# A change to a kernel

A Trainium2 kernel in raw Bass. Each change is traced through the code before it is run; then its result is given, and at the end why.

## The inputs

From the reference program:

~~~python
kernel_name = 'mk_gnn_resnorm_d2_gnn_r8_ac1039'
_drawn_inputs = setup_inputs
def setup_inputs(seed: int=0):
    np.random.seed(seed)
    _w = jnp.asarray
    def _rec_inputs():
        import jax
        import jax.numpy as jnp
        _gk = jax.random.key(seed)
        x = -0.0009044 + 1 * jax.random.normal(jax.random.fold_in(_gk, 1), (12500, 32), jnp.float32)
        src = jax.random.randint(jax.random.fold_in(_gk, 2), (400000,), 0, 12500, jnp.int32)
        dst = jax.random.randint(jax.random.fold_in(_gk, 3), (400000,), 0, 12500, jnp.int32)
        _o = jnp.argsort(dst, stable=True)
        src = src[_o]
        dst = dst[_o]
        edge_attr_32 = -9.77346e-05 + 0.999888 * jax.random.normal(jax.random.fold_in(_gk, 12), (400000, 32), jnp.float32)
        return (x, src, dst, edge_attr_32)
    x, src, dst, edge_attr_32 = _rec_inputs()
    def _L0_gnn_setup():
        import jax, jax.numpy as jnp
        import numpy as np
        N_NODES = 6250
        N_EDGES = 200000
        D_FEAT = 32
        key = jax.random.key(seed)
        k1, k2, k3, k4 = jax.random.split(key, 4)
        node_feat = jax.random.normal(k1, (N_NODES, D_FEAT), dtype=jnp.float32)
        edge_feat = jax.random.normal(k2, (N_EDGES, D_FEAT), dtype=jnp.float32)
        eps = jnp.zeros((1,), dtype=jnp.float32)
        src = jax.random.randint(k3, (N_EDGES,), 0, N_NODES, dtype=jnp.int64)
        dst = jax.random.randint(k4, (N_EDGES,), 0, N_NODES, dtype=jnp.int64)
        return {'node_feat': node_feat, 'edge_feat': edge_feat, 'eps': eps, 'src': src, 'dst': dst}
    _L0_gnn_all = _L0_gnn_setup()
    _L0_gnn_in = {k: v for k, v in _L0_gnn_all.items() if k in ('eps',)}
    del _L0_gnn_all
    def _L1_gnn_setup():
        import jax, jax.numpy as jnp
        import numpy as np
        N_NODES = 12500
        key = jax.random.key(seed)
        k1, k2, k3 = jax.random.split(key, 3)
        node_f = jax.random.normal(k1, (N_NODES, 32), dtype=jnp.float32)
        src = jax.random.randint(k2, (200000,), 0, N_NODES, dtype=jnp.int64)
        dst = jax.random.randint(k3, (200000,), 0, N_NODES, dtype=jnp.int64)
        return {'node_f': node_f, 'src': src, 'dst': dst}
    _L1_gnn_all = _L1_gnn_setup()
    _L1_gnn_in = {k: v for k, v in _L1_gnn_all.items() if k in ()}
    del _L1_gnn_all
    return {'x': x, 'src': src, 'dst': dst, 'edge_attr_32': edge_attr_32, 'L0_gnn_eps': _L0_gnn_in['eps']}
def setup_inputs(seed=0):
    import zlib
    import numpy as np
    out = dict(_drawn_inputs(seed))
    spreads = {}
    factors = {}
    for name, (base, spread) in spreads.items():
        noise = np.random.default_rng([zlib.crc32(name.encode()), seed]).standard_normal(out[name].shape)
        drawn = base * np.exp(spread * noise) if base else spread * noise
        out[name] = jnp.asarray(drawn.astype(out[name].dtype))
    for name, factor in factors.items():
        out[name] = (out[name] * factor).astype(out[name].dtype)
    return out
~~~

## The kernel

This version passes the check below. Parts that the changes do not touch are left out, as marked.

~~~python
import concourse.bass as bass
from concourse import mybir
from contextlib import ExitStack
F32, BF16, F16, I32, U32 = mybir.dt.float32, mybir.dt.bfloat16, mybir.dt.float16, mybir.dt.int32, mybir.dt.uint32
ALU = mybir.AluOpType
ACT = mybir.ActivationFunctionType
AX = mybir.AxisListType
P = 128
PARTS = 3
SPAN = 7
LN_EPS = 1e-5
ROUND = 12582912.0
def build(nc, x, src, dst, edge, eps, out, table, x1):
    N, D = x.shape
    E = src.shape[0]
    J = 25
    GE = P * J
    G = E // GE
    W = P
    C = -(-N // P)
    DE = D + 1
    D3 = PARTS * D
    TAIL = N - (P - 1) * C
    JG = 8
    JA = 16
    BANDS = [(0, P - 16), (P - 16, P - 1)]
    NC = 93
    CE0 = E - NC * GE
    NG = CE0 // (JG * P)
    KEYS = C * SPAN
    HK = KEYS // 2
    CH = 5
    CC, CS = C // 2, CH * SPAN
    HB = J // CH - 1
    BT, LT = HB * CH, CH
    HT = [13, J - 13]
    HS = [n * SPAN for n in HT]
# ... lines 38 to 41 left out
    with ExitStack() as ctx:
        def allocators(stack):
            return (lambda name, shape, dt=F32: stack.enter_context(nc.sbuf_tensor(name, shape, dt)),
                    lambda name: stack.enter_context(nc.psum_tensor(name, [P, 512], F32)))
        sb, pb = allocators(ctx)
        def sem(name):
            return ctx.enter_context(nc.semaphore(name))
# ... lines 49 to 54 left out
        ident = sb("ident", [P, P])
        fold = sb("fold", [D3, D])
# ... lines 57 to 64 left out
        eps_t = sb("eps_t", [P, 1])
        ln_eps = sb("ln_eps", [P, 1])
        acc = sb("acc", [D3, P * C + W])
        r_out = sb("r_out", [P, C])
        r_in = sb("r_in", [P, C])
        x_parts = sb("x_parts", [P, C, D3], BF16)
# ... lines 71 to 80 left out
        s_x = sem("s_x")
        s_prep = sem("s_prep")
        s_in = [sem(f"s_in{k}") for k in range(2)]
        s_mark = sem("s_mark")
# ... lines 85 to 91 stand in the diff
                self.s, self.n = s, 0
            def __call__(self, ins):
# ... lines 94 to 100 stand in the diff
            return ap.unsqueeze(1).to_broadcast([P, n, P])
        def load_indices(sp, g, n, src_d, dst_d, base_d, s):
            e0, ne = g * (n * P), n * P
            sp.dma_start(src_d, src[bass.ds(e0, ne)].rearrange("(p j) -> p j", p=P)).then_inc(s, 16)
# ... lines 105 to 107 left out
        def load_edges(sp, g, edge_d, s):
            e0 = g * GE
            sp.dma_start(edge_d.rearrange("p j d -> p (j d)"),
                         edge[bass.ds(e0, GE), :].rearrange("(p j) d -> p (j d)", p=P)).then_inc(s, 16)
        def gathers(gp, j0, j1, nodes, rows_d, src_d, s):
            for j in range(j0, j1):
                gp.indirect_dma_start(
# ... lines 115 to 122 stand in the diff
            def _(gp):
                gp.iota(iota_i[:, :], [[1, P]], base=0, channel_multiplier=0).then_inc(s_const, 1)
                gp.iota(col_i[:, :], [[0, 1]], base=0, channel_multiplier=1).then_inc(s_const, 1)
                gp.iota(keys_i, [[1, KEYS]], base=0, channel_multiplier=0).then_inc(s_const, 1)
            @block.vector
# ... lines 128 to 133 stand in the diff
                V(ve.tensor_copy(key_iota, keys_i))
                V(ve.tensor_copy(iota[:, :], iota_i[:, :]))
                V(ve.tensor_copy(iota_ps, iota_i[:, :]))
                V(ve.tensor_copy(col[:, :], col_i[:, :]))
# ... lines 138 to 173 left out
                src_t = sb("src_t", [P, 2, J], I32)
                dst_t = sb("dst_t", [P, 2, J], I32)
                base_t = sb("base_t", [P, 2, 1], I32)
                edge_t = sb("edge_t", [P, 2, J, D])
                rows = sb("rows", [P, 2, J, D])
                msg = sb("msg", [P, J, DE])
                rel = sb("rel", [P, J])
# ... lines 181 to 183 left out
                dst_hot = sb("dst_hot", [P, J, W])
# ... lines 185 to 198 left out
                first = sb("first", [J, NC])
# ... lines 200 to 212 left out
                z_rows = [[sem(f"z_rows{k}{piece}") for piece in "ab"] for k in range(2)]
# ... lines 214 to 389 left out
                    def _(gp):
                        for h in range(2):
                            gp.iota(pick_i[:, h, :], [[1, max(HT)], [0, SPAN]], base=h * HT[0], channel_multiplier=0).then_inc(s_const, 1)
                        def step(g, slot, use, building):
                            if starts(g):
                                gp.wait_ge(s_in[slot], (use + 1) * 64)
                                gp.sem_inc(s_mark, 1)
                                for piece, (j0, j1) in enumerate(HALVES):
                                    gathers(gp, j0, j1, x[:, :], rows[:, slot, :, :], src_t[:, slot, :], z_rows[slot][piece])
                        turns(gp, step)
# ... lines 400 to 434 left out
                            def sums(j0, j1):
                                for j in range(j0, j1):
                                    last = te.matmul(agg[:, :], msg[:, j, :], dst_hot[:, j, :], start=(j == 0), stop=(j == J - 1))
                                return last
# ... lines 439 to 484 left out
        def layer_1():
# ... lines 486 to 495 left out
            def within(k, lo, hi):
                return not isinstance(k, int) or lo <= k <= hi
            def up_to(k, most):
                return min(k, most) if isinstance(k, int) else k
            with ExitStack() as own:
                sb, pb = allocators(own)
                src_t = sb("src_1", [P, 2, JG], I32)
                dst_t = sb("dst_1", [P, 2, JG], I32)
                rows = sb("rows_1", [P, 2, JG, D3], BF16)
                rel = sb("rel_1", [P, JG])
                dst_hot = sb("dst_hot_1", [P, JG, W], BF16)
                hi_g = sb("hi_g1", [P, 2, LT])
                key_g = sb("key_g1", [P, 2, LT])
                hi_hot = sb("hi_hot_1", [P, 2, LT, P], BF16)
                key_hot = sb("key_hot_1", [P, 2, LT, KEYS], BF16)
# ... lines 511 to 521 stand in the diff
                l_rows = [sem(f"l_rows{k}") for k in range(2)]
                l_load = [[sem(f"l_load{k}{h}") for h in range(2)] for k in range(2)]
# ... lines 524 to 526 left out
                l_chunk = sem("l_chunk")
                l_place = sem("l_place")
# ... lines 529 to 534 stand in the diff
                l_put = sem("l_put")
                l_counts = sem("l_counts")
                l_prod = sem("l_prod")
                with nc.Block() as block:
                    @block.sync
                    def _(sp):
                        def step(k, slot, use):
                            for h in range(2):
                                if within(k, 2, NC - 1):
                                    sp.wait_ge(l_half, k * 2 + (h - 3))
                                sp.dma_start(counts[:, slot, h, 0:HB, :, :].rearrange("p q c d -> p (q c d)"),
                                             stash[h][bass.ds(k, 1), :, :].squeeze(0)).then_inc(l_load[slot][h], 16)
                        each(sp, step, NC - 1)
                    @block.gpsimd
                    def _(gp):
                        def step(k, slot, use):
                            gp.wait_ge(l_src, k + 1)
                            gp.sem_inc(s_mark, 1)
                            if within(k, 2, NG):
                                gp.wait_ge(l_sum, k - 1)
                                gp.sem_inc(s_mark, 1)
                            gathers(gp, 0, JG, table[:, :], rows[:, slot, :, :], src_t[:, slot, :], l_rows[slot])
                        each(gp, step, NG - 1)
                    @block.vector
                    def _(ve):
                        ve.sem_inc(l_moved, 1)
                        def step(k, slot, use):
# ... lines 562 to 571 left out
                            if building:
# ... lines 573 to 575 left out
                                if within(k, 2, NC - 1):
                                    ve.wait_ge(l_built, k * LT - LT)
                                ve.tensor_tensor(hi_hot[:, slot, :, :], tiles_of(iota_ps, LT), last_dim(hi_g[:, slot, :], P), ALU.is_equal)
                                for t in range(LT):
                                    last = ve.tensor_scalar(key_hot[:, slot, t, :], key_iota, key_g[:, slot, t:t + 1], None, ALU.is_equal)
# ... lines 581 to 591 stand in the diff
                                ve.tensor_tensor(dst_hot[:, :, :], tiles_of(iota_ps, JG), last_dim(rel_all[:, bass.ds(k, 1), :].squeeze(1), W),
                                                 ALU.is_equal).then_inc(l_hot, 1)
                            if placing:
# ... lines 595 to 597 left out
                                for h in range(2):
                                    last = ve.tensor_copy(slots[0:HS[h], h, :], slot_ps[0:HS[h], h * D:(h + 1) * D])
                                last.then_inc(l_place, 1)
                                first = ve.value_load(first_i[0:1, bass.ds(k - 2, 1)], min_val=0, max_val=N - 1)
                                ve.wait_ge(l_put, k - 1)
# ... lines 603 to 625 stand in the diff
                        def step(k, slot, use):
                            other = 1 - slot
                            gathered = within(k, 1, NG)
                            building = within(k, 0, NC - 1)
                            applying = within(k, 1, NC)
                            placing = within(k, 2, NC + 1)
                            def build(t):
# ... lines 633 to 642 left out
                            def sum_rows():
# ... lines 644 to 647 left out
                                if within(k, 2, NG):
                                    te.wait_ge(l_added, k - 1)
# ... lines 650 to 655 stand in the diff
                                if c0 == 0:
                                    te.wait_ge(l_counts, up_to(k, NC) * LT)
                                    if within(k, 2, NC):
# ... lines 659 to 675 left out
                            def put_slots():
# ... lines 677 to 679 left out
                                for h in range(2):
                                    last = te.matmul(put, slots[0:HS[h], h, :], place_hot[0:HS[h], h, :], start=(h == 0), stop=(h == 1))
# ... lines 682 to 687 stand in the diff
                            apply(CC // 2, CC)
# ... lines 689 to 699 stand in the diff
            src_t, dst_t, rows, rel, dst_hot, agg = buffers
            v0 = V.n
            g_in, g_rows, g_v, g_a, g_pe = (sem(f"g_{what}{layer}") for what in ("in", "rows", "v", "a", "pe"))
# ... lines 703 to 705 left out
            with nc.Block() as block:
# ... lines 707 to 713 left out
                def _(sp):
                    with when_lost(sp):
                        with sp.Fori(0, groups) as g:
                            sp.wait_ge(g_v, g * VT + 1)
                            load_indices(sp, g, n, src_t[:, 0, 0:n], dst_t[:, 0, 0:n], None, g_in)
                            if layer == 0:
                                load_edges(sp, g, edge_t[:, 0, :, :], g_in)
                @block.gpsimd
                def _(gp):
                    with when_lost(gp):
                        with gp.Fori(0, groups) as g:
                            gp.wait_ge(g_in, (g + 1) * IN)
                            gp.sem_inc(s_mark, 1)
                            gathers(gp, 0, n, nodes, rows[:, 0, :, :], src_t[:, 0, :], g_rows)
# ... lines 728 to 734 stand in the diff
                            ve.tensor_copy(rel[:, 0:n], dst_t[:, 0, 0:n]).then_inc(g_v, 1)
                            if layer == 0:
                                ve.wait_ge(g_rows, (g + 1) * (16 * n))
                                ve.tensor_tensor(edge_t[:, 0, :, :], edge_t[:, 0, :, :], rows[:, 0, :, :], ALU.add).then_inc(g_v, 1)
# ... lines 739 to 749 left out
                    def _(sc):
                        with when_lost(sc):
                            with sc.Fori(0, groups) as g:
                                sc.wait_ge(g_v, g * VT + 3)
                                sc.activation(msg[:, :, 0:D], edge_t[:, 0, :, :], ACT.Relu).then_inc(g_a, 1)
                @block.tensor
                def _(te):
                    with when_lost(te):
                        with te.Fori(0, groups) as g:
                            if layer == 0:
                                te.wait_ge(g_a, g + 1)
                            else:
                                te.wait_ge(g_rows, (g + 1) * (16 * n))
                            te.sem_inc(s_mark, 1)
# ... lines 764 to 918 stand in the diff
    import concourse.bacc as _bacc
# ... lines 920 to 923 left out
    for name in _INS:
        a = _np.ascontiguousarray(inputs[name])
        arrays[f"in_{name}"] = a
        args.append(nc.dram_tensor(f"in_{name}", a.shape, _mybir.dt.from_np(a.dtype), kind="ExternalInput").ap())
# ... lines 928 to 930 left out
    table = nc.dram_tensor("table", (padded, PARTS * d), _mybir.dt.bfloat16, kind="Internal").ap()
    x1 = nc.dram_tensor("x1", (padded, d), _mybir.dt.float32, kind="Internal").ap()
# ... lines 933 to 935 left out
~~~

## The check

Each version is built for the chip and then run in the instruction-level simulator with its race detector on. The run must end, and the outputs must be finite and agree with the reference within bounds. A version can fail by a data race, a semaphore race, a deadlock, NaN or inf, wrong values, a read of memory that it has not written, or a refusal by the build. The simulator fills memory that was never written with NaN and refuses most reads of bytes that still belong to an earlier tile. The race detector takes semaphore waits and drains, with what follows from them, as order. Queue order serves between TensorE's matmuls and transposes, except in the row-tile case below; on another engine it does not order a compute instruction's write after an earlier compute instruction's read, whatever the distance. It also counts as data races, when nothing orders them, two engines on one PSUM bank and 32-partition quadrant, reads included; two matmuls from different row tiles of one tiling mode into one bank and quadrant; and two Pool instructions in which different Q7 cores both read or both write the same 16 partitions, the cores being counted from each operand's start partition. A wait on an engine's compute instruction covers its earlier compute instructions. Most reads of SBUF or PSUM bytes last written under another tensor's name are refused, padding included.

## Change 1, to the kernel above

~~~diff
--- before.py
+++ after.py
@@ -85,7 +85,6 @@
         s_v = sem("s_v")
         s_a = sem("s_a")
         s_pe = sem("s_pe")
-        s_gp = sem("s_gp")
         s_out = sem("s_out")
         class Tally:
             def __init__(self, s):
@@ -94,7 +93,7 @@
                 ins.then_inc(self.s, 1)
                 self.n += 1
                 return self.n
-        V, A, PE, GP = Tally(s_v), Tally(s_a), Tally(s_pe), Tally(s_gp)
+        V, A, PE = Tally(s_v), Tally(s_a), Tally(s_pe)
         def last_dim(ap, n):
             return ap.unsqueeze(2).to_broadcast([ap.shape[0], ap.shape[1], n])
         def tiles_of(ap, n):
@@ -115,8 +114,9 @@
                     rows_d[:, j, :], None, nodes,
                     bass.IndirectOffsetOnAxis(ap=src_d[:, j:j + 1].bitcast(U32), axis=0),
                 ).then_inc(s, 16)
-        first_layer = ctx.enter_context(ExitStack())
-        x_0 = first_layer.enter_context(nc.sbuf_tensor("x_0", [P, C, D], F32))
+        x_0 = sb("x_0", [P, C, D])
+        rstd = sb("rstd", [P, C])
+        zeros = sb("zeros", [P, 1])
         keys_i = hi_all[:, :, :].rearrange("p j g -> p (j g)")[:, 0:KEYS].bitcast(I32)
         with nc.Block() as block:
             @block.gpsimd
@@ -128,6 +128,7 @@
             def _(ve):
                 V(ve.memset(zero_bf[:, :], 0.0))
                 V(ve.memset(ones[:, :], 1.0))
+                V(ve.memset(zeros[:, :], 0.0))
                 V(ve.memset(ones_row[:, :], 1.0))
                 V(ve.memset(ln_eps[:, :], LN_EPS))
                 ve.wait_ge(s_const, 3)
@@ -511,11 +512,13 @@
                 half = CC * J * SPAN
                 counts = sb("counts", [P, 2, 2, half + 1], BF16)[:, :, :, 0:half].rearrange("p s h (q c d) -> p s h q c d", c=CC, d=CS)
                 prod = sb("prod", [D3, J * SPAN])
+                agg_sb = sb("agg_sb", [D3, W])
                 slots = sb("slots", [max(HS), 2, D])
                 place_hot = sb("place_hot", [max(HS), 2, W])
                 built = [own.enter_context(nc.psum_tensor(f"built_1{k}", [P, 2, 512], F32)) for k in range(2)]
                 applied = pb("applied")[0:D3, 0:J * SPAN]
-                agg = pb("agg_1")[0:D3, 0:W]
+                agg_bank = pb("agg_1")
+                agg, folded = agg_bank[0:D3, 0:W], agg_bank[0:D, W:2 * W]
                 small = pb("small")
                 slot_ps = small[0:max(HS), 0:2 * D]
                 put = small[0:D, 2 * D:2 * D + W]
@@ -529,6 +532,11 @@
                 l_added = sem("l_added")
                 l_moved = sem("l_moved")
                 l_sum = sem("l_sum")
+                l_copied = sem("l_copied")
+                l_folded = sem("l_folded")
+                l_clear = sem("l_clear")
+                l_root = sem("l_root")
+                l_rin = sem("l_rin")
                 l_built = sem("l_built")
                 l_half = sem("l_half")
                 l_slot = sem("l_slot")
@@ -581,11 +589,13 @@
                                 last.then_inc(l_chunk, 1)
                             if adding:
                                 base = ve.value_load(first_g[0:1, bass.ds(k - 1, 1)], min_val=0, max_val=N - 1)
-                                ve.wait_ge(l_sum, k)
+                                ve.wait_ge(l_folded, k)
+                                if isinstance(k, int) and k == 1:
+                                    ve.wait_ge(l_clear, 1)
                                 if within(k, 2, NG):
                                     ve.wait_ge(l_moved, up_to(k - 1, NC + 1))
-                                window = acc[:, bass.ds(base, W)]
-                                ve.tensor_tensor(window, window, agg[:, :], ALU.add).then_inc(l_added, 1)
+                                window = acc[0:D, bass.ds(base, W)]
+                                ve.tensor_tensor(window, window, folded, ALU.add).then_inc(l_added, 1)
                                 if within(k, 1, NG - 2):
                                     next_sources(k + 1, other)
                             if hot:
@@ -603,23 +613,33 @@
                                 ve.wait_ge(l_added, up_to(k, NG))
                                 window = acc[0:D, bass.ds(first, W)]
                                 ve.tensor_tensor(window, window, put, ALU.add).then_inc(l_moved, 1)
+                            if isinstance(k, int) and k == NC:
+                                ve.tensor_tensor(x_0[:, :, :], x_0[:, :, :], wide(rstd, 0, C), ALU.mult).then_inc(l_rin, 1)
+                                ve.wait_ge(l_root, 1)
+                                ve.reciprocal(r_in[:, :], r_in[:, :]).then_inc(l_rin, 1)
                         each(ve, step, LAST)
                     @block.scalar
                     def _(sc):
                         def step(k, slot, use):
+                            if isinstance(k, int) and k == 0:
+                                sc.activation(acc[0:D, :], zeros[0:D, 0:1].to_broadcast([D, P * C + W]), ACT.Copy).then_inc(l_clear, 1)
+                            if isinstance(k, int) and k == NC:
+                                sc.activation(r_in[:, :], r_in[:, :], ACT.Sqrt).then_inc(l_root, 1)
+                            if within(k, 1, NG):
+                                sc.wait_ge(l_sum, k)
+                                if within(k, 2, NG):
+                                    sc.wait_ge(l_folded, k - 1)
+                                sc.activation(agg_sb[:, :], agg, ACT.Copy).then_inc(l_copied, 1)
+                            if within(k, 0, NC - 1):
+                                for t in range(LT):
+                                    sc.wait_ge(l_built, k * LT + (t + 1))
+                                    sc.activation(counts[:, slot, :, HB, :, t * SPAN:(t + 1) * SPAN],
+                                                  built[(slot * LT + t) % 2][:, :, 0:HK].rearrange("p h (c d) -> p h c d", d=SPAN), ACT.Copy).then_inc(l_counts, 1)
                             if within(k, 1, NC):
                                 sc.wait_ge(l_half, k * 2)
                                 if within(k, 2, NC):
                                     sc.wait_ge(l_slot, k - 1)
                                 sc.activation(prod[:, :], applied[:, :], ACT.Copy).then_inc(l_prod, 1)
-                            if within(k + 1, 0, NC - 1):
-                                built_counts(sc, k + 1, 1 - slot)
-                        def built_counts(sc, k, slot):
-                            for t in range(LT):
-                                sc.wait_ge(l_built, k * LT + (t + 1))
-                                sc.activation(counts[:, slot, :, HB, :, t * SPAN:(t + 1) * SPAN],
-                                              built[(slot * LT + t) % 2][:, :, 0:HK].rearrange("p h (c d) -> p h c d", d=SPAN), ACT.Copy).then_inc(l_counts, 1)
-                        built_counts(sc, 0, 0)
                         each(sc, step, LAST)
                     @block.tensor
                     def _(te):
@@ -650,6 +670,11 @@
                                 for j in range(JG):
                                     last = te.matmul(agg[:, :], rows[:, other, j, :], dst_hot[:, j, :], start=(j == 0), stop=(j == JG - 1))
                                 last.then_inc(l_sum, 1)
+                            def fold_rows():
+                                if not gathered:
+                                    return
+                                te.wait_ge(l_copied, k)
+                                te.matmul(folded, fold[:, :], agg_sb[:, :], start=True, stop=True).then_inc(l_folded, 1)
                             def apply(c0, c1):
                                 if not applying:
                                     return
@@ -682,6 +707,7 @@
                                 last.then_inc(l_put, 1)
                             sum_rows()
                             apply(0, CC // 2)
+                            fold_rows()
                             fold_slots()
                             build(0)
                             build(1)
@@ -689,11 +715,11 @@
                             build(2)
                             apply(CC, CC + CC // 2)
                             build(3)
+                            build(4)
                             put_slots()
                             apply(CC + CC // 2, C)
-                            build(4)
                         each(te, step, LAST)
-                general_sums(1, table[:, :], CH, D3, (src_t, dst_t, rows, rel, dst_hot, agg), None, None)
+                general_sums(1, table[:, :], CH, D, (src_t, dst_t, rows, rel, dst_hot, agg), None, None)
         def general_sums(layer, nodes, n, M, buffers, edge_t, msg):
             groups = E // (n * P)
             assert groups * n * P == E
@@ -728,7 +754,7 @@
                 @block.vector
                 def _(ve):
                     with when_lost(ve):
-                        ve.memset(acc[:, :], 0.0).then_inc(g_v, 1)
+                        ve.memset(acc[0:M, :], 0.0).then_inc(g_v, 1)
                         with ve.Fori(0, groups) as g:
                             v = g * VT + 1
                             ve.wait_ge(g_in, (g + 1) * IN)
@@ -764,155 +790,243 @@
                             with te.Fori(0, C) as w:
                                 te.wait_ge(g_v, g * VT + w * 3 + (B + 2))
                                 for j in range(n):
-                                    lhs = msg[:, j, :] if layer == 0 else rows[:, 0, j, :]
-                                    last = te.matmul(agg[0:M, :], lhs, dst_hot[:, j, :], start=(j == 0), stop=(j == n - 1))
+                                    parts = [msg[:, j, :]] if layer == 0 else [rows[:, 0, j, m * D:(m + 1) * D] for m in range(PARTS)]
+                                    for m, part in enumerate(parts):
+                                        last = te.matmul(agg[0:M, :], part, dst_hot[:, j, :], start=(j + m == 0), stop=(j == n - 1 and m == len(parts) - 1))
                                 last.then_inc(g_pe, 1)
-        def in_steps(steps, loaded):
-            tallies = {"vector": V, "scalar": A, "tensor": PE, "gpsimd": GP}
-            done, ahead = dict(loaded), {engine: t.n for engine, t in tallies.items()}
-            for engine, name, _, _ in steps:
-                if engine in tallies:
-                    ahead[engine] += 1
-                    done[name] = (tallies[engine].s, ahead[engine])
-            with nc.Block() as block:
-                for engine, register in (("vector", block.vector), ("scalar", block.scalar),
-                                         ("tensor", block.tensor), ("gpsimd", block.gpsimd), ("sync", block.sync)):
-                    mine = [step for step in steps if step[0] == engine]
-                    if not mine:
-                        continue
-                    @register
-                    def _(eng, mine=mine, engine=engine):
-                        for _, name, after, issue in mine:
-                            for a in after:
-                                eng.wait_ge(*done[a])
-                            if engine in tallies:
-                                tallies[engine](issue(eng))
-                            else:
-                                issue(eng)
-        def finish(layer, x_n):
-            K, TC = (DE, 14) if layer == 0 else (D3, 5)
-            rounds = [(c, min(TC, C - c)) for c in range(0, C, TC)]
-            CUT = -(-len(rounds) // 2)
+        TC = 14
+        FR = [(c, min(TC, C - c)) for c in range(0, C, TC)]
+        CUT = 4
+        PART = [(0, CUT * TC), (CUT * TC, C)]
+        def wide(ap, c0, c1):
+            return ap[:, c0:c1].unsqueeze(2).to_broadcast([P, c1 - c0, D])
+        def finish_0():
             with ExitStack() as own:
                 sb, pb = allocators(own)
-                y = sb(f"y{layer}", [P, C, D])
-                sq = sb(f"sq{layer}", [P, C, D])
-                stat = sb(f"stat{layer}", [P, C])
-                var = sb(f"var{layer}", [P, C])
-                rstd = sb(f"rstd{layer}", [P, C])
-                scale = sb(f"scale{layer}", [P, C])
-                turn = [pb(f"turn{layer}{k}") for k in range(4)]
-                steps, loaded = [], {}
-                def add(engine, name, after, issue):
-                    steps.append((engine, name, after, issue))
-                def turned(te, k):
-                    c0, n = rounds[k]
-                    for t in range(n):
-                        c = c0 + t
-                        last = te.transpose(turn[k % 4][:, t * K:(t + 1) * K], acc[0:K, c:c + (P - 1) * C + 1:C], ident[0:K, 0:K])
-                    return last
-                def round_steps(k):
-                    c0, n = rounds[k]
-                    bank = turn[k % 4][:, 0:n * K]
-                    y_k, x_k, r_k = y[:, c0:c0 + n, :], x_n[:, c0:c0 + n, :], r_in[:, c0:c0 + n]
-                    if layer == 0:
-                        bank = bank.rearrange("p (t m) -> p t m", m=K)
-                        return [("vector", f"y {k}", [f"turned {k}", "eps"], lambda ve: ve.scalar_tensor_tensor(
-                                    y_k, x_k, eps_t[:, 0:1], bank[:, :, 0:D], ALU.mult, ALU.add)),
-                                ("vector", f"used {k}", [], lambda ve: ve.tensor_scalar(r_k, bank[:, :, D], 1.0, None, ALU.max))]
-                    return [("vector", f"used {k}", [f"turned {k}"], lambda ve: ve.tensor_reduce(
-                                y_k, bank.rearrange("p (t a f) -> p t f a", a=PARTS, f=D), AX.X, ALU.add))]
-                for k in range(len(rounds)):
-                    add("tensor", f"turned {k}", [f"used {k - 4}"] if k >= 4 else [], lambda te, k=k: turned(te, k))
-                cut = rounds[CUT][0]
-                parts = [(0, cut, CUT - 1), (cut, C, len(rounds) - 1)]
-                queues = []
-                for h, (c0, c1, last_round) in enumerate(parts):
-                    def wide(ap, c0=c0, c1=c1):
-                        return ap[:, c0:c1].unsqueeze(2).to_broadcast([P, c1 - c0, D])
-                    def of(t, c0=c0, c1=c1):
-                        return t[:, c0:c1, 0:D]
-                    def cols(t, c0=c0, c1=c1):
-                        return t[:, c0:c1]
-                    q = []
-                    def step(engine, name, after, issue, h=h, q=q):
-                        q.append((engine, f"{name} {'ab'[h]}", [f"{a} {'ab'[h]}" if isinstance(a, str) else f"{a[0]}" for a in after], issue))
-                    for k in range(h * CUT, last_round + 1):
-                        q.extend(round_steps(k))
-                    last_sums = (f"used {last_round}",)
-                    if layer == 0:
-                        step("vector", "out", [], lambda ve, cols=cols: ve.tensor_scalar(cols(r_out), cols(hist), 1.0, None, ALU.max))
-                        step("scalar", "root out", ["out"], lambda sc, cols=cols: sc.activation(cols(r_out), cols(r_out), ACT.Sqrt))
-                        step("scalar", "root in", [last_sums], lambda sc, cols=cols: sc.activation(cols(r_in), cols(r_in), ACT.Sqrt))
-                    else:
-                        step("vector", "normed", [last_sums], lambda ve, of=of, wide=wide: ve.tensor_tensor(of(y), of(y), wide(r_in), ALU.mult))
-                        step("vector", "y", ["normed", ("x_n",)], lambda ve, of=of: ve.tensor_tensor(of(y), of(y), of(x_n), ALU.add))
-                    step("vector", "total", [last_sums] if layer == 0 else ["y"], lambda ve, of=of, cols=cols: ve.tensor_reduce(cols(stat), of(y), AX.X, ALU.add))
-                    step("vector", "mean", ["total"], lambda ve, cols=cols: ve.tensor_scalar(cols(stat), cols(stat), 1.0 / D, None, ALU.mult))
-                    step("vector", "centred", ["mean"], lambda ve, of=of, wide=wide: ve.tensor_tensor(of(y), of(y), wide(stat), ALU.subtract))
-                    step("scalar", "squares", ["centred"], lambda sc, of=of: sc.activation(of(sq), of(y), ACT.Square))
-                    step("vector", "var", ["squares"], lambda ve, of=of, cols=cols: ve.tensor_reduce(cols(var), of(sq), AX.X, ALU.add))
-                    step("scalar", "deviation", ["var"], lambda sc, cols=cols: sc.activation(
-                        cols(rstd), cols(var), ACT.Sqrt, bias=ln_eps[:, 0:1], scale=1.0 / D))
-                    step("vector", "rstd", ["deviation"], lambda ve, cols=cols: ve.reciprocal(cols(rstd), cols(rstd)))
-                    if layer == 0:
-                        step("vector", "r_out", ["root out"], lambda ve, cols=cols: ve.reciprocal(cols(r_out), cols(r_out)))
-                        step("vector", "r_in", ["root in"], lambda ve, cols=cols: ve.reciprocal(cols(r_in), cols(r_in)))
-                        step("vector", "scale", ["rstd", "r_out"], lambda ve, cols=cols: ve.tensor_tensor(cols(scale), cols(rstd), cols(r_out), ALU.mult))
-                        step("vector", "left 0", ["scale"], lambda ve, of=of, wide=wide: ve.tensor_tensor(of(sq), of(y), wide(scale), ALU.mult))
-                        for n in range(PARTS):
-                            def cut(c0=c0, c1=c1, n=n):
-                                return x_parts[:, c0:c1, n * D:(n + 1) * D]
-                            step("scalar", f"part {n}", [f"left {n}"], lambda sc, of=of, cut=cut: sc.activation(cut(), of(sq), ACT.Copy))
-                            if n < PARTS - 1:
-                                step("vector", f"left {n + 1}", [f"part {n}"], lambda ve, of=of, cut=cut: ve.tensor_tensor(of(sq), of(sq), cut(), ALU.subtract))
-                        step("sync", "table", [f"part {PARTS - 1}"], lambda sp, c0=c0, c1=c1: sp.dma_start(
-                            table.rearrange("(p c) d -> p (c d)", c=C)[:, c0 * D3:c1 * D3], x_parts[:, c0:c1, :].rearrange("p c d -> p (c d)")).then_inc(s_out, 16))
-                    step("vector", "output", ["rstd"], lambda ve, of=of, wide=wide: ve.tensor_tensor(of(x_n), of(y), wide(rstd), ALU.mult))
-                    if layer == 0:
-                        step("sync", "kept", ["output"], lambda sp, c0=c0, c1=c1: sp.dma_start(
-                            x1.rearrange("(p c) d -> p (c d)", c=C)[:, c0 * D:c1 * D], x_n[:, c0:c1, :].rearrange("p c d -> p (c d)")).then_inc(s_out, 16))
-                    else:
-                        for n, (p0, p1) in enumerate(BANDS):
-                            step("sync", f"stored {n}", ["output"] if n == 0 else [], lambda sp, c0=c0, c1=c1, p0=p0, p1=p1: sp.dma_start(
-                                out[p0 * C:p1 * C, :].rearrange("(p c) d -> p (c d)", c=C)[:, c0 * D:c1 * D],
-                                x_n[p0:p1, c0:c1, :].rearrange("p c d -> p (c d)")).then_inc(s_out, 16))
-                        if c0 < TAIL:
-                            step("sync", "last stored", [], lambda sp, c0=c0, c1=min(c1, TAIL): sp.dma_start(
-                                out[(P - 1) * C + c0:(P - 1) * C + c1, :].rearrange("(p c) d -> p (c d)", p=1),
-                                x_n[P - 1:P, c0:c1, :].rearrange("p c d -> p (c d)")).then_inc(s_out, 16))
-                    queues.append(q)
-                if layer == 0:
-                    def ready(ve):
+                y = x_0
+                sq = sb("sq0", [P, C, D])
+                stat = sb("stat0", [P, C])
+                var = sb("var0", [P, C])
+                scale = sb("scale0", [P, C])
+                turn = [pb(f"turn0{k}") for k in range(4)]
+                f_turn = sem("f_turn")
+                f_used = sem("f_used")
+                f_eps = sem("f_eps")
+                f_degree = sem("f_degree")
+                f_root = sem("f_root")
+                f_stat = sem("f_stat")
+                f_centred = sem("f_centred")
+                f_squares = sem("f_squares")
+                f_var = sem("f_var")
+                f_dev = sem("f_dev")
+                f_scale = sem("f_scale")
+                f_left = sem("f_left")
+                f_part = sem("f_part")
+                f_table = sem("f_table")
+                def part_of(h, n):
+                    c0, c1 = PART[h]
+                    return x_parts[:, c0:c1, n * D:(n + 1) * D]
+                with nc.Block() as block:
+                    @block.tensor
+                    def _(te):
+                        for k, (c0, n) in enumerate(FR):
+                            if k >= 4:
+                                te.wait_ge(f_used, k - 3)
+                            for t in range(n):
+                                last = te.transpose(turn[k % 4][:, t * DE:(t + 1) * DE], acc[0:DE, c0 + t:c0 + t + (P - 1) * C + 1:C], ident[0:DE, 0:DE])
+                            last.then_inc(f_turn, 1)
+                    @block.vector
+                    def _(ve):
+                        def sums(k):
+                            c0, n = FR[k]
+                            bank = turn[k % 4][:, 0:n * DE].rearrange("p (t m) -> p t m", m=DE)
+                            ve.wait_ge(f_turn, k + 1)
+                            ve.scalar_tensor_tensor(y[:, c0:c0 + n, :], x_0[:, c0:c0 + n, :], eps_t[:, 0:1], bank[:, :, 0:D], ALU.mult, ALU.add)
+                            ve.tensor_scalar(r_in[:, c0:c0 + n], bank[:, :, D], 1.0, None, ALU.max).then_inc(f_used, 1)
+                        def mean(h):
+                            c0, c1 = PART[h]
+                            ve.wait_ge(f_used, (CUT, len(FR))[h])
+                            ve.tensor_reduce(stat[:, c0:c1], y[:, c0:c1, :], AX.X, ALU.add).then_inc(f_stat, 1)
+                            ve.wait_ge(f_stat, 2 * h + 1)
+                            ve.tensor_scalar(stat[:, c0:c1], stat[:, c0:c1], 1.0 / D, None, ALU.mult).then_inc(f_stat, 1)
+                        def centred(h):
+                            c0, c1 = PART[h]
+                            ve.wait_ge(f_stat, 2 * h + 2)
+                            ve.tensor_tensor(y[:, c0:c1, :], y[:, c0:c1, :], wide(stat, c0, c1), ALU.subtract).then_inc(f_centred, 1)
+                        def variance(h):
+                            c0, c1 = PART[h]
+                            ve.wait_ge(f_squares, h + 1)
+                            ve.tensor_reduce(var[:, c0:c1], sq[:, c0:c1, :], AX.X, ALU.add).then_inc(f_var, 1)
+                        def scaled(h):
+                            c0, c1 = PART[h]
+                            ve.wait_ge(f_dev, h + 1)
+                            ve.reciprocal(rstd[:, c0:c1], rstd[:, c0:c1]).then_inc(f_scale, 1)
+                            ve.wait_ge(f_scale, 2 * h + 2)
+                            ve.tensor_tensor(scale[:, c0:c1], rstd[:, c0:c1], r_out[:, c0:c1], ALU.mult).then_inc(f_scale, 1)
+                            ve.wait_ge(f_scale, 2 * h + 3)
+                            ve.tensor_tensor(sq[:, c0:c1, :], y[:, c0:c1, :], wide(scale, c0, c1), ALU.mult).then_inc(f_left, 1)
+                        def left(h, after_left, after_part):
+                            c0, c1 = PART[h]
+                            ve.wait_ge(f_left, after_left)
+                            ve.wait_ge(f_part, after_part)
+                            ve.tensor_tensor(sq[:, c0:c1, :], sq[:, c0:c1, :], part_of(h, 0), ALU.subtract).then_inc(f_left, 1)
+                        def last_part(h, after_left, after_part):
+                            c0, c1 = PART[h]
+                            ve.wait_ge(f_left, after_left)
+                            ve.wait_ge(f_part, after_part)
+                            ve.tensor_tensor(part_of(h, 2), sq[:, c0:c1, :], part_of(h, 1), ALU.subtract).then_inc(f_table, 1)
                         ve.wait_ge(s_x, 64)
-                        return ve.tensor_scalar(eps_t[:, :], eps_t[:, :], 2.0, None, ALU.add)
-                    add("vector", "eps", [], ready)
-                else:
-                    add("sync", "x_n", [], lambda sp: sp.dma_start(x_n[:, :, :].rearrange("p c d -> p (c d)"), x1.rearrange("(p c) d -> p (c d)", c=C)).then_inc(s_x, 16))
-                    loaded["x_n"] = (s_x, 80)
-                first, second = queues
-                ahead = sum(len(round_steps(k)) for k in range(CUT))
-                steps += first[:ahead]
-                del first[:ahead]
-                while first or second:
-                    steps += first[:1] + second[:1]
-                    del first[:1], second[:1]
-                if layer == 0:
-                    add("gpsimd", "cleared", ["output b"], lambda gp: gp.memset(acc[:, :], 0.0))
-                stores = sum(engine == "sync" and name != "x_n" for engine, name, _, _ in steps)
-                stored[0] += 16 * stores
-                def all_stored(sp, n=stored[0]):
-                    sp.wait_ge(s_out, n)
-                add("sync", "all stored", [], all_stored)
-                in_steps(steps, loaded)
-        stored = [0]
-        hist = first_layer.enter_context(nc.psum_tensor("hist", [P, 512], F32))[:, 0:C]
-        layer_0()
-        finish(0, x_0)
-        first_layer.close()
+                        ve.tensor_scalar(eps_t[:, :], eps_t[:, :], 2.0, None, ALU.add).then_inc(f_eps, 1)
+                        ve.tensor_scalar(r_out[:, :], hist[:, :], 1.0, None, ALU.max).then_inc(f_degree, 1)
+                        ve.wait_ge(f_eps, 1)
+                        for k in range(CUT - 1):
+                            sums(k)
+                        ve.wait_ge(f_root, 1)
+                        ve.reciprocal(r_out[:, :], r_out[:, :]).then_inc(f_scale, 1)
+                        sums(CUT - 1)
+                        mean(0)
+                        sums(CUT)
+                        centred(0)
+                        for k in range(CUT + 1, len(FR)):
+                            sums(k)
+                        mean(1)
+                        variance(0)
+                        centred(1)
+                        scaled(0)
+                        variance(1)
+                        left(0, 1, 1)
+                        scaled(1)
+                        last_part(0, 2, 2)
+                        left(1, 3, 3)
+                        last_part(1, 4, 4)
+                    @block.scalar
+                    def _(sc):
+                        def squares(h):
+                            c0, c1 = PART[h]
+                            sc.wait_ge(f_centred, h + 1)
+                            sc.activation(sq[:, c0:c1, :], y[:, c0:c1, :], ACT.Square).then_inc(f_squares, 1)
+                        def deviation(h):
+                            c0, c1 = PART[h]
+                            sc.wait_ge(f_var, h + 1)
+                            sc.activation(rstd[:, c0:c1], var[:, c0:c1], ACT.Sqrt, bias=ln_eps[:, 0:1], scale=1.0 / D).then_inc(f_dev, 1)
+                        def part(h, n, after_left):
+                            c0, c1 = PART[h]
+                            sc.wait_ge(f_left, after_left)
+                            sc.activation(part_of(h, n), sq[:, c0:c1, :], ACT.Copy).then_inc(f_part, 1)
+                        sc.wait_ge(f_degree, 1)
+                        sc.activation(r_out[:, :], r_out[:, :], ACT.Sqrt).then_inc(f_root, 1)
+                        squares(0)
+                        deviation(0)
+                        squares(1)
+                        part(0, 0, 1)
+                        deviation(1)
+                        part(0, 1, 2)
+                        part(1, 0, 3)
+                        part(1, 1, 4)
+                    @block.sync
+                    def _(sp):
+                        for h, (c0, c1) in enumerate(PART):
+                            sp.wait_ge(f_table, h + 1)
+                            sp.dma_start(table.rearrange("(p c) d -> p (c d)", c=C)[:, c0 * D3:c1 * D3],
+                                         x_parts[:, c0:c1, :].rearrange("p c d -> p (c d)")).then_inc(s_out, 16)
+                        sp.wait_ge(s_out, 32)
+        def finish_1():
+            with ExitStack() as own:
+                sb, pb = allocators(own)
+                x_n = x_0
+                y = sb("y1", [P, C, D])
+                sq = sb("sq1", [P, C, D])
+                stat = sb("stat1", [P, C])
+                var = sb("var1", [P, C])
+                turn = [pb(f"turn1{k}") for k in range(4)]
+                h_turn = sem("h_turn")
+                h_used = sem("h_used")
+                h_stat = sem("h_stat")
+                h_centred = sem("h_centred")
+                h_squares = sem("h_squares")
+                h_var = sem("h_var")
+                h_dev = sem("h_dev")
+                h_rstd = sem("h_rstd")
+                h_done = sem("h_done")
+                with nc.Block() as block:
+                    @block.tensor
+                    def _(te):
+                        for k, (c0, n) in enumerate(FR):
+                            if k >= 4:
+                                te.wait_ge(h_used, k - 3)
+                            for t in range(n):
+                                last = te.transpose(turn[k % 4][:, t * D:(t + 1) * D], acc[0:D, c0 + t:c0 + t + (P - 1) * C + 1:C], ident[0:D, 0:D])
+                            last.then_inc(h_turn, 1)
+                    @block.vector
+                    def _(ve):
+                        def normed(k):
+                            c0, n = FR[k]
+                            ve.wait_ge(h_turn, k + 1)
+                            ve.tensor_tensor(y[:, c0:c0 + n, :], turn[k % 4][:, 0:n * D].rearrange("p (t m) -> p t m", m=D),
+                                             wide(r_in, c0, c0 + n), ALU.mult).then_inc(h_used, 1)
+                        def mean(h):
+                            c0, c1 = PART[h]
+                            ve.wait_ge(h_used, (CUT, len(FR))[h])
+                            ve.tensor_tensor(y[:, c0:c1, :], y[:, c0:c1, :], x_n[:, c0:c1, :], ALU.add).then_inc(h_stat, 1)
+                            ve.wait_ge(h_stat, 3 * h + 1)
+                            ve.tensor_reduce(stat[:, c0:c1], y[:, c0:c1, :], AX.X, ALU.add).then_inc(h_stat, 1)
+                            ve.wait_ge(h_stat, 3 * h + 2)
+                            ve.tensor_scalar(stat[:, c0:c1], stat[:, c0:c1], 1.0 / D, None, ALU.mult).then_inc(h_stat, 1)
+                        def centred(h):
+                            c0, c1 = PART[h]
+                            ve.wait_ge(h_stat, 3 * h + 3)
+                            ve.tensor_tensor(y[:, c0:c1, :], y[:, c0:c1, :], wide(stat, c0, c1), ALU.subtract).then_inc(h_centred, 1)
+                        def variance(h):
+                            c0, c1 = PART[h]
+                            ve.wait_ge(h_squares, h + 1)
+                            ve.tensor_reduce(var[:, c0:c1], sq[:, c0:c1, :], AX.X, ALU.add).then_inc(h_var, 1)
+                        def result(h):
+                            c0, c1 = PART[h]
+                            ve.wait_ge(h_dev, h + 1)
+                            ve.reciprocal(rstd[:, c0:c1], rstd[:, c0:c1]).then_inc(h_rstd, 1)
+                            ve.wait_ge(h_rstd, h + 1)
+                            ve.tensor_tensor(x_n[:, c0:c1, :], y[:, c0:c1, :], wide(rstd, c0, c1), ALU.mult).then_inc(h_done, 1)
+                        for k in range(CUT):
+                            normed(k)
+                        mean(0)
+                        normed(CUT)
+                        centred(0)
+                        for k in range(CUT + 1, len(FR)):
+                            normed(k)
+                        variance(0)
+                        mean(1)
+                        result(0)
+                        centred(1)
+                        variance(1)
+                        result(1)
+                    @block.scalar
+                    def _(sc):
+                        for h, (c0, c1) in enumerate(PART):
+                            sc.wait_ge(h_centred, h + 1)
+                            sc.activation(sq[:, c0:c1, :], y[:, c0:c1, :], ACT.Square).then_inc(h_squares, 1)
+                            sc.wait_ge(h_var, h + 1)
+                            sc.activation(rstd[:, c0:c1], var[:, c0:c1], ACT.Sqrt, bias=ln_eps[:, 0:1], scale=1.0 / D).then_inc(h_dev, 1)
+                    @block.sync
+                    def _(sp):
+                        stores = 0
+                        for h, (c0, c1) in enumerate(PART):
+                            sp.wait_ge(h_done, h + 1)
+                            for p0, p1 in BANDS:
+                                sp.dma_start(out[p0 * C:p1 * C, :].rearrange("(p c) d -> p (c d)", c=C)[:, c0 * D:c1 * D],
+                                             x_n[p0:p1, c0:c1, :].rearrange("p c d -> p (c d)")).then_inc(s_out, 16)
+                                stores += 1
+                            if c0 < TAIL:
+                                t1 = min(c1, TAIL)
+                                sp.dma_start(out[(P - 1) * C + c0:(P - 1) * C + t1, :].rearrange("(p c) d -> p (c d)", p=1),
+                                             x_n[P - 1:P, c0:t1, :].rearrange("p c d -> p (c d)")).then_inc(s_out, 16)
+                                stores += 1
+                        sp.wait_ge(s_out, 32 + 16 * stores)
+        with nc.psum_tensor("hist", [P, 512], F32) as hist_bank:
+            hist = hist_bank[:, 0:C]
+            layer_0()
+            finish_0()
         layer_1()
-        with nc.sbuf_tensor("x_1", [P, C, D], F32) as x_1:
-            finish(1, x_1)
+        finish_1()
 _INS = ['x', 'src', 'dst', 'edge_attr_32', 'L0_gnn_eps']
 def kernel(**inputs):
     import numpy as _np
~~~

### Trace

1. Hunks in order.
 - `s_gp`/`GP` go. `x_0`, `rstd` and `zeros` join the outer stack, and `zeros` is memset in the first Vector block.
 - Layer 1 adds SBUF `agg_sb` [96,128]. `folded` takes columns 128..255 of PSUM bank `agg_1`, partitions 0..31. New semaphores: `l_copied`, `l_folded`, `l_clear`, `l_root`, `l_rin`.
 - Vector adds `folded` into `acc[0:D]`. At k == NC it scales `x_0` and inverts `r_in`.
 - Scalar clears `acc[0:D]`, takes the root of `r_in`, copies `agg`, and moves the counts of step k before `prod`.
 - TensorE gains `fold_rows`; `build(4)` moves ahead of `put_slots`.
 - `general_sums` takes M = D with three accumulated parts.
 - `in_steps`/`finish` become `finish_0`/`finish_1`. `hist` closes before layer 1, and `x1` is no longer written.

2. Constants: C = 98, NC = 93, CE0 = 102400, NG = 100, KEYS = 686. FR has 7 rounds of 14; PART is (0,56) and (56,98); TAIL = 54.

3. Shared bank `agg_1`: can TensorE write it while Scalar or Vector reads? At step k `sum_rows` has `te.wait_ge(l_added, k - 1)`, so Vector's read of folded k-1 is over, and that followed `l_folded` k-1, which followed `l_copied` k-1. Scalar reads `agg` after `l_sum` k, and TensorE writes `folded` only after `te.wait_ge(l_copied, k)`. Vector reads after `l_folded` k. At k = 1 nothing earlier exists; at k = 100 the same chain holds. No two engines meet in the bank.

4. Does `start=True` on `folded` spoil `agg`? The Trainium skill's PSUM page says first_mm clears the bits of the bank and written quadrants, not data. The `agg` group is closed and already copied, and the next group opens with its own start. Nothing accumulates across it.

5. `agg_sb` reuse: Scalar waits `l_folded` k-1 before rewriting. The matmul shapes are lhsT `fold` [96,32], rhs [96,128], out [32,128], all fp32, and 256 columns fit the bank.

6. `acc` clear: Scalar's Copy of a zero broadcast over [32, 12672] signals `l_clear`, and Vector waits for it at k = 1. `zeros` was written under its own name in the first block. Adding at k = 2 waits `l_moved` 1, met by the initial `sem_inc`; is it ordered after adding 1? `l_folded` 2 follows `sum_rows` 2, which waited `l_added` 1. Ordered. Step 3 needs `l_moved` 2, given by placing at step 2, which itself waited `l_added` 2.

7. Moving Vector's wait from `l_sum` to `l_folded`: the later rewrite of `dst_hot` and `next_sources` relied on it. `fold_rows` comes after `sum_rows` on TensorE, and a wait on its matmul's increment covers TensorE's earlier matmuls and the waits it had passed before them, so both remain covered.

8. Counts moved to step k: can Scalar overwrite a slot still being applied? Step k writes slot k%2, last read by apply at step k-1 (batch k-2). Scalar's preceding `prod` k-1 waited `l_half` (k-1)*2. For k = 2 that is 2, the end of apply at step 1; for k = 93 no counts are made. Apply k waits `l_counts` k*5: 5 at k = 1, supplied by Scalar step 0; 465 at k = 93, the total. It closes.

9. Cycle check. Scalar step k: `l_sum` k, then builds k, then `l_half` 2k. TensorE step k: sum, first apply, fold (needs `l_copied` k), slots, builds, then the last apply. Every Scalar wait is met by something earlier on TensorE in the same order. Scalar issues the counts of step k before `prod` k, so `prod` k cannot block counts k. At k = 0 TensorE runs only builds, and Scalar the clear of `acc[0:D]` and the counts. The body of `build` is left out; its bank reuse presumably follows counts, whose order is unchanged.

10. `isinstance(k, int) and k == NC`: would a register k skip it? `within` returns True for a register, so building (limit 92) in a register step 93 would already be wrong; the passing printed guards make 93 a Python integer, as they do 0 and 1. There `x_0` becomes centred y times rstd, the former output. `r_in` gets Sqrt, `l_root`, then reciprocal. Block ends precede and follow.

11. `finish_0` by numbers. In-place y on `x_0` is elementwise. `f_used` reaches 4 before mean(0) and 7 before mean(1); bank reuse waits k-3. `f_stat`: 1,2 then 3,4. `f_scale`: `r_out` 1, scaled(0) 2,3, scaled(1) 4,5, matching waits 2,3 and 4,5. `f_left`: scaled0 1, left0 2, scaled1 3, left1 4. `f_part`: p00 1, p01 2, p10 3, p11 4. The calls (1,1), (2,2), (3,3), (4,4) match.

12. Does scaled(0) overwrite `sq` while variance(0) still reads it on Vector? Queue order does not serve, but `f_var` to Scalar's deviation to `f_dev` does. left(0) overwrites `sq` after p00 through `f_part` 1. Engine order: Scalar needs centred(1) before p00, and Vector issues centred(1) before scaled(0). No cycle. The third part is the bf16 result of sq minus part 1, as before; the table DMA waits `f_table`.

13. `finish_1`: `h_stat` runs 1..3 and 4..6 with waits 1,2,3 and 4,5,6. result(0) waits `h_dev` 1 before centred(1), and Scalar supplies it without needing centred(1). Writing `x_n` follows the residual read through `h_stat`. Stores number 3 + 2 = 5, wait 112. `turn1` uses 448 columns; `turn0` uses 462.

14. Space: layer 1 now keeps `x_0`, 12544 B, plus `rstd` and `agg_sb`. Printed tensors (acc 50688, counts 68608, x_parts 18816, key_hot 13720 and the rest) leave room, but the total cannot be formed because declarations are left out. PSUM needs 8 banks in layer 1, `iota_ps` included, with `hist` closed.

15. `general_sums` for layer 1: start at j+m = 0, stop at n-1 with m = 2, writing `agg[0:32]`; `acc[0:M]` is cleared. The three slices add to the same sum.

16. Forecast: no fault found. The riskiest new access is `folded` sharing a bank with `agg`, closed by `te.wait_ge(l_copied, k)` together with the `l_added` wait. What remains is unseen space and omitted waits.

Verdict before the run: it passes the check (chance of passing: 83 in 100).

### Result

The version passed the check. It also gave the right result on a Trainium2 chip.

## Why change 1 passed

A near version deadlocked:

~~~text
DeadlockException: Deadlock detected!
simulate(): machine quiescent with 9 timeline(s) still parked — deadlock:
  Core 0: DVE waits for an instruction of its own.
  The program has branches, so an instruction said to be still to come may never run.
  Core 0: DVE is stuck at I-3653 (TensorTensor, kernel.py:868): f_scale (Sem144) is 4 and must be >= 5. DVE I-3653 (TensorTensor, kernel.py:868) would add 1, but DVE is stuck at it.
[cut]
~~~

From that version to this one (the hunks that bear on the fault; 3 others are left out):

~~~diff
--- before.py
+++ after.py
@@ -865,7 +862,7 @@
                             ve.wait_ge(f_dev, h + 1)
                             ve.reciprocal(rstd[:, c0:c1], rstd[:, c0:c1]).then_inc(f_scale, 1)
-                            ve.wait_ge(f_scale, 3 * h + 2)
+                            ve.wait_ge(f_scale, 2 * h + 2)
                             ve.tensor_tensor(scale[:, c0:c1], rstd[:, c0:c1], r_out[:, c0:c1], ALU.mult).then_inc(f_scale, 1)
-                            ve.wait_ge(f_scale, 3 * h + 3)
+                            ve.wait_ge(f_scale, 2 * h + 3)
                             ve.tensor_tensor(sq[:, c0:c1, :], y[:, c0:c1, :], wide(scale, c0, c1), ALU.mult).then_inc(f_left, 1)
                         def left(h, after_left, after_part):
~~~

The version holds because each semaphore target in `finish_0` can be reached. The tightest place is the `f_scale` sequence, where Vector waits for its own earlier increments.

The reciprocal of `r_out` makes `f_scale` 1. `scaled(0)` raises it to 2 with the reciprocal of `rstd` and to 3 with the `scale` multiply. `scaled(1)` raises it to 4 and then 5. The waits `ve.wait_ge(f_scale, 2 * h + 2)` and `ve.wait_ge(f_scale, 2 * h + 3)` ask for 2 and 3, then 4 and 5, so each is met by what was issued just before it.

In the near version the lines were `3 * h + 2` and `3 * h + 3`. For h = 0 they give the same 2 and 3. For h = 1 the first asks for 5 while only 4 exist. The message says so: `f_scale (Sem144) is 4 and must be >= 5`, and I-3653 itself would add the missing 1.

The rule is plain from the code and the message: a wait ahead of the increment that it needs, on the same engine, never passes. The near version was simulated only; on a chip it is not run. The other risky access, `folded` beside `agg` in one bank, is ordered by `te.wait_ge(l_copied, k)` and the printed `l_added` wait.

The trace in hindsight. Step 11 decided it: it counts `f_scale` to 1, then 2,3, then 4,5, against waits 2,3 and 4,5. Step 12 adds the ordering of `sq`, and step 3 the shared bank. 

Step 9 rests on left-out lines: `build` "presumably follows counts", and its claim about every Scalar wait includes `l_slot`, whose increment is not printed. Step 10 infers from guards how `each` calls `step`, and step 14 leaves the space total unformed. The pass settles these doubts for the build and the simulator, and the chip run separately gave the right result.

To carry over. When separate steps are rewritten as a helper run once per half with semaphore targets computed from h, list the increments in issue order and check each target for h = 1 as well as h = 0; a wrong multiplier gives the right value at h = 0.
